# Two attention layers, each followed by a routed mixture-of-experts feed-forward block

A Trainium2 kernel in Tile, and a series of changes to it. Each change is traced through the code, then its result is given.

The kernel keeps the residual `xs` in SBUF and runs layer 0 attention over 16 units of one batch and four heads, each unit taking 16 half-steps of a software timetable that `at`, `later` and `tick` keep. Queries and keys are split into high and low float32r parts in `big`, in four pair slots of RA, RB, LA and LB; `coarse` finds a row maximum, which enters the score matmul as an extra contraction row. TensorE writes scores into PSUM banks, ScalarE applies Exp, VectorE and GpSimd accumulate denominators, and `den` and `outproj` normalise and add into `xs`. A `Route` picks experts, scatters rows to DRAM sorted by expert, `ffn` runs one expert per 128-row tile, and `combine` gathers the rows back; layer 1 repeats attention on the context and a top-2 route. Tile draws the dependencies and slots from the order in which the code writes the instructions.

## The kernel

This version passes the check below.

~~~python
from contextlib import ExitStack
import numpy as np
import concourse.bass as bass
import concourse.tile as tile
from concourse import mybir
from concourse._compat import with_exitstack
F32 = mybir.dt.float32
F32R = mybir.dt.float32r
I32 = mybir.dt.int32
AF = mybir.ActivationFunctionType
ALU = mybir.AluOpType
AX = mybir.AxisListType
PSUM = bass.MemoryType.PSUM
DRAM = bass.MemoryType.DRAM
B, S, D = 4, 512, 128
H, DH = 16, 64
CK = 32
NT = S // 128
NE = 8
EPS = 1e-5
GROUPS = ((0, 1), (2, 3))
_C = {}
_n = 0
for _k, _w in (
    ("id", 128), ("one", 128), ("u", 128), ("e0", 1), ("e64", 1), ("nhalf", 4),
    ("m16", 16), ("desc", 8), ("tri", 64), ("s128", 20), ("j", 48), ("sel", 128),
):
    _C[_k] = slice(_n, _n + _w)
    _n += _w
C_N = _n
def const_array():
    c = np.zeros((128, C_N), np.float32)
    p = np.arange(128)
    c[:, _C["id"]] = np.eye(128)
    c[:, _C["one"]] = 1.0
    c[:, _C["u"]] = p[:, None] < p[None, :]
    c[0, _C["e0"]] = 1.0
    c[64, _C["e64"]] = 1.0
    for h in range(4):
        c[64 + h, _C["sel"].start + h * CK : _C["sel"].start + (h + 1) * CK] = 1.0
    c[:, _C["nhalf"]] = -0.5
    c[:, _C["m16"]] = (p[:, None] // 8) == np.arange(16)[None]
    c[:, _C["desc"]] = NE - np.arange(NE)
    c[:, _C["tri"]] = (np.arange(NE)[None, :] <= np.arange(NE)[:, None]).reshape(1, 64)
    c[:, _C["s128"]] = 128 * np.arange(20)
    c[:, _C["j"]] = np.arange(48)
    return c
@with_exitstack
def tile_block(
    ctx, tc, x, ctx_in, lmg, lmb, llg, llb, Wq, Wkv, Wout, rw, rb, w1, w2,
    wq1, wkv1, wcat, Wr, Wg, Wu, Wd, cst_in, out,
):
    nc = tc.nc
    E = ctx.enter_context
    ET = mybir.EngineType
    pass
    one = E(tc.tile_pool(name="one", bufs=1))
    p2 = E(tc.tile_pool(name="p2", bufs=2))
    dr = E(tc.tile_pool(name="dr", bufs=1, space=DRAM))
    psS = E(tc.tile_pool(name="psS", bufs=3, space=PSUM))
    psC = E(tc.tile_pool(name="psC", bufs=2, space=PSUM))
    psV = E(tc.tile_pool(name="psV", bufs=1, space=PSUM))
    psM = E(tc.tile_pool(name="psM", bufs=2, space=PSUM))
    def bank(pool, tag):
        return pool.tile([128, 512], F32, name=f"ps{tag}", tag=tag)
    now = [0]
    todo = {}
    def at(hs, f, *args):
        assert hs >= now[0]
        todo.setdefault(hs, []).append((lambda: f(*args)) if args else f)
    def later(k, f, *args):
        at(now[0] + k, f, *args)
    def tick():
        q = todo.get(now[0], [])
        while q:
            q.pop(0)()
        todo.pop(now[0], None)
        now[0] += 1
    def drain():
        while todo:
            tick()
    def mm(out, lhsT, rhs, start=True, stop=True):
        nc.tensor.matmul(out, lhsT, rhs, start=start, stop=stop)
    def mm3(out, lhs, rhs, start=True, stop=True):
        mm(out, lhs[0], rhs[0], start, False)
        mm(out, lhs[0], rhs[1], False, False)
        mm(out, lhs[1], rhs[0], False, stop)
    def sub_hi(eng, lo, full, hi):
        eng.tensor_tensor(lo, full, hi.bitcast(F32), ALU.subtract)
    def dup(dst, src):
        nc.sync.dma_start(dst.bitcast(F32), src.bitcast(F32))
    def bc(ap, shape):
        return ap.to_broadcast(shape)
    def layer_norm(dst, src, n):
        st = {}
        def stats():
            t = p2.tile([128, NT, 6], F32, name="ln_st", tag="ln_st")
            mv = p2.tile([128, NT, 2], F32, name="ln_mv", tag="ln_mv")
            for i in range(n):
                nc.vector.bn_stats(t[:, i, :], src[:, i, :])
            for i in range(n):
                nc.vector.bn_aggr(mv[:, i, :], t[:, i, :])
            ve = p2.tile([128, NT], F32, name="ln_ve", tag="ln_ve")
            nc.vector.tensor_scalar(ve[:, :n], mv[:, :n, 1], EPS, None, ALU.add)
            rs = p2.tile([128, NT], F32, name="ln_rs", tag="ln_rs")
            nc.gpsimd.tensor_tensor(rs[:, :n], ve[:, :n], nhalf[:, :n], ALU.pow)
            st["mv"], st["rs"] = mv, rs
        def apply():
            mv, rs = st["mv"], st["rs"]
            for i in range(n):
                nc.vector.tensor_scalar(
                    dst[:, i, :], src[:, i, :], mv[:, i, 0:1], rs[:, i : i + 1],
                    ALU.subtract, ALU.mult,
                )
        return stats, apply
    def transposed(z, pool, tag):
        ps = bank(pool, tag)
        for i in range(NT):
            nc.tensor.transpose(ps[:, i * 128 : (i + 1) * 128], z[:, i, :], ident)
        return ps
    xs = one.tile([128, B * NT, 128], F32, name="xs")
    cst = one.tile([128, C_N - 128], F32, name="cst")
    def load_x(b):
        nc.sync.dma_start(xs[:, b * NT : (b + 1) * NT, :], x[b].rearrange("(t p) d -> p t d", p=128))
    load_x(0)
    nc.sync.dma_start(cst, cst_in[:, : C_N - 128])
    ident, ones, nhalf = cst[:, _C["id"]], cst[:, _C["one"]], cst[:, _C["nhalf"]]
    ones32 = ones[:, 0:32]
    gb = one.tile([128, 4], F32, name="gb")
    for i, p in enumerate((llg, llb, lmg, lmb)):
        nc.sync.dma_start(gb[:, i : i + 1], p.rearrange("(p o) -> p o", o=1))
    rws = one.tile([128, NE], F32, name="rws")
    rbs = one.tile([128, NE], F32, name="rbs")
    wrs = one.tile([128, NE], F32, name="wrs")
    wo = one.tile([128, 8, 128], F32, name="wo")
    selm = one.tile([128, 128], F32R, name="selm")
    wp = one.tile([128, 6144], F32R, name="wp", tag="wp")
    whi = wp[:, 0:3072].rearrange("p (i c) -> p i c", i=3)
    wlo = wp[:, 3072:6144].rearrange("p (i c) -> p i c", i=3)
    Wt = [(whi[:, i, :], wlo[:, i, :]) for i in range(3)]
    NS = 4
    big = one.tile([128, NS * 4096], F32R, name="big")
    stk = big.rearrange("p (s k i c) -> p s k i c", s=NS, k=4, i=2)
    RA, RB, LA, LB = ([stk[:, s, k] for s in range(NS)] for k in range(4))
    Ahi = one.tile([128, B, H, CK], F32R, name="Ahi")
    Alo = one.tile([128, B, H, CK], F32R, name="Alo")
    vcz = [one.tile([128, H, DH], F32, name=f"vcz{i}") for i in range(2)]
    vcd = dr.tile([B, CK, H, DH], F32, name="vcd")
    with tc.tile_pool(name="raw", bufs=1) as raw:
        wraw = raw.tile([128, 3, 1024], F32, name="wraw")
        cx = raw.tile([128, 1, 128], F32, name="cx")
        sraw = raw.tile([128, 128], F32, name="sraw")
        nc.sync.dma_start(sraw, cst_in[:, _C["sel"]])
        srcs = (Wq, Wkv[:, 0:1024], Wkv[:, 1024:2048])
        for i in (0, 1):
            nc.scalar.dma_start(wraw[:, i, :], srcs[i])
        nc.scalar.dma_start(cx[:, 0, :], ctx_in.rearrange("b k d -> (b k) d"))
        nc.scalar.dma_start(wraw[:, 2, :], srcs[2])
        nc.scalar.dma_start(wo, Wout.rearrange("(p r) d -> r p d", r=128))
        for b in range(1, B):
            load_x(b)
        nc.sync.dma_start(rws, rw)
        nc.sync.dma_start(rbs, rb.partition_broadcast(128))
        nc.sync.dma_start(wrs, Wr)
        for v in vcz:
            nc.gpsimd.memset(v, 0.0)
        def split_w(i):
            nc.scalar.copy(whi[:, i, :], wraw[:, i, :])
            sub_hi(nc.vector if i == 0 else nc.gpsimd, wlo[:, i, :], wraw[:, i, :], whi[:, i, :])
        lat, V, mcx = {}, {}, {}
        def prep_batch(b):
            z = one.tile([128, NT, 128], F32, name="lnz", tag="lnz")
            n1 = layer_norm(z, xs[:, b * NT : (b + 1) * NT, :], NT)
            n2 = layer_norm(z, z, NT)
            st = {}
            def tr():
                st["ps"] = transposed(z, psM, "m")
            def ev():
                st["lf"] = one.tile([128, 512], F32, name="latf", tag="latf")
                nc.vector.tensor_scalar(st["lf"], st["ps"], gb[:, 0:1], gb[:, 1:2], ALU.mult, ALU.add)
                hi = p2.tile([128, 512], F32R, name="lathi", tag="lathi")
                lo = p2.tile([128, 512], F32R, name="latlo", tag="latlo")
                nc.scalar.copy(hi, st["lf"])
                lat[b] = (hi, lo)
            def lo_():
                hi, lo = lat[b]
                sub_hi(nc.vector, lo, st["lf"], hi)
            return [n1[0], n1[1], n2[0], n2[1], tr, ev, lo_]
        def proj_q(b, pr):
            s = (b * 8 + pr) % NS
            sl = slice(pr * 128, pr * 128 + 128)
            ra, rb_ = RA[s], RB[s]
            ps = bank(psM, "m")
            mm3(ps, (Wt[0][0][:, sl], Wt[0][1][:, sl]), lat[b])
            nc.scalar.copy(ra[0:64, 0, :], ps[0:64, :])
            nc.scalar.copy(ra[64:128, 1, :], ps[64:128, :])
            dup(ra[64:128, 0, :], ra[0:64, 0, :])
            dup(ra[0:64, 1, :], ra[64:128, 1, :])
            def lo():
                sub_hi(nc.vector, rb_[0:64, 0, :], ps[0:64, :], ra[0:64, 0, :])
                sub_hi(nc.vector, rb_[64:128, 1, :], ps[64:128, :], ra[64:128, 1, :])
            later(1, lo)
        def proj_k(b, pr):
            s = (b * 8 + pr) % NS
            sl = slice(pr * 128, pr * 128 + 128)
            la, lb = LA[s], LB[s]
            ps = bank(psM, "m")
            mm3(ps, (Wt[1][0][:, sl], Wt[1][1][:, sl]), lat[b])
            nc.scalar.copy(la[0:64, 0, :], ps[0:64, :])
            nc.scalar.copy(la[64:128, 1, :], ps[64:128, :])
            dup(lb[0:64, 0, :], la[0:64, 0, :])
            dup(lb[64:128, 1, :], la[64:128, 1, :])
            def lo():
                sub_hi(nc.vector, la[64:128, 0, :], ps[0:64, :], la[0:64, 0, :])
                sub_hi(nc.vector, la[0:64, 1, :], ps[64:128, :], la[64:128, 1, :])
            later(1, lo)
        def proj_v(b, g, hh):
            if hh == 0:
                V[(b, g)] = p2.tile([128, NT, 256], F32, name="V", tag="V")
            v = V[(b, g)]
            ps = bank(psM, "m")
            sl = slice(g * 256, g * 256 + 256)
            for i in range(2):
                ts = slice((hh * 2 + i) * 128, (hh * 2 + i) * 128 + 128)
                mm3(
                    ps[:, i * 256 : i * 256 + 256],
                    (lat[b][0][:, ts], lat[b][1][:, ts]),
                    (Wt[2][0][:, sl], Wt[2][1][:, sl]),
                )
            nc.scalar.copy(v[:, hh * 2 : hh * 2 + 2, :].rearrange("p a c -> p (a c)"), ps)
        def prep_ctx():
            cn = raw.tile([128, 1, 128], F32, name="cn")
            for f in layer_norm(cn, cx, 1):
                f()
            ps = bank(psM, "m")
            nc.tensor.transpose(ps[:, 0:128], cn[:, 0, :], ident)
            cT = raw.tile([128, 128], F32, name="cT")
            nc.vector.tensor_scalar(cT, ps[:, 0:128], gb[:, 2:3], gb[:, 3:4], ALU.mult, ALU.add)
            ch = raw.tile([128, 128], F32R, name="ch")
            cl = raw.tile([128, 128], F32R, name="cl")
            nc.scalar.copy(ch, cT)
            sub_hi(nc.vector, cl, cT, ch)
            kT = raw.tile([128, 8, 128], F32, name="kTc")
            qT = raw.tile([128, 8, 128], F32, name="wqT")
            for hh in range(2):
                ps = bank(psM, "m")
                for i in range(4):
                    sl = slice((hh * 4 + i) * 128, (hh * 4 + i) * 128 + 128)
                    mm(ps[:, i * 128 : i * 128 + 128], wraw[:, 1, sl], cT)
                nc.scalar.copy(kT[:, hh * 4 : hh * 4 + 4, :].rearrange("p a c -> p (a c)"), ps)
                ps = bank(psC, "c")
                for i in range(4):
                    sl = slice((hh * 4 + i) * 128, (hh * 4 + i) * 128 + 128)
                    nc.tensor.transpose(ps[:, i * 128 : i * 128 + 128], wraw[:, 0, sl], ident)
                nc.vector.tensor_copy(qT[:, hh * 4 : hh * 4 + 4, :].rearrange("p a c -> p (a c)"), ps)
            for gg in range(2):
                for par in range(2):
                    ps = bank(psS, "s")
                    r = slice(par * 64, par * 64 + 64)
                    for i in range(4):
                        mm(ps[:, i * 128 : i * 128 + 128], qT[r, gg * 4 + i, :], kT[r, gg * 4 + i, :])
                    pv = ps.rearrange("p (h b k) -> p h b k", h=4, b=B)
                    hs = slice(gg * 8 + par, gg * 8 + 8, 2)
                    ah = Ahi[:, :, hs, :].rearrange("p b h k -> p h b k")
                    nc.scalar.copy(ah, pv)
                    sub_hi(nc.vector, Alo[:, :, hs, :].rearrange("p b h k -> p h b k"), pv, ah)
            return ch, cl
        def prep_vctx(c):
            vc = raw.tile([128, H * DH], F32, name="vc")
            for hh in range(2):
                ps = bank(psC, "c")
                sl = slice(hh * 512, hh * 512 + 512)
                mm3(ps, c, (Wt[2][0][:, sl], Wt[2][1][:, sl]))
                nc.scalar.copy(vc[:, sl], ps)
            nc.sync.dma_start(vcd.rearrange("b k h d -> (b k) (h d)"), vc)
        def load_vcz(b):
            v = vcz[b % 2]
            for j in range(4):
                nc.sync.dma_start(v[CK * j : CK * j + CK, j::4, :], vcd[b, :, j::4, :])
        def ctx_max(b):
            m = p2.tile([128, H, NT], F32, name="mcx", tag="mcx")
            mcx[b] = m
            def mk(t):
                def f():
                    ps = bank(psC, "c")
                    mm(ps, lat[b][0][:, t * 128 : t * 128 + 128], Ahi[:, b, :, :].rearrange("p h k -> p (h k)"))
                    nc.vector.tensor_reduce(
                        m[:, :, t], ps.rearrange("p (h k) -> p h k", k=CK), AX.X, ALU.max, negate=True
                    )
                return f
            return [mk(t) for t in range(NT)]
        def coarse(b, pr):
            s = (b * 8 + pr) % NS
            s0 = (b * 8 + pr // 2 * 2) % NS
            mc = p2.tile([128, 2, NT], F32, name="mc", tag="mc")
            st = {}
            def mk(i, t):
                def f():
                    ps = bank(psC, "c")
                    mm(ps, RA[s][:, i, t * 128 : t * 128 + 128], LA[s][:, i, :])
                    nc.vector.tensor_reduce(mc[:, i, t : t + 1], ps, AX.X, ALU.max, negate=True)
                return f
            def g0():
                st["m"] = p2.tile([128, 2, NT], F32, name="mm", tag="mm")
                nc.vector.tensor_tensor(st["m"], mc, mcx[b][:, pr * 2 : pr * 2 + 2, :], ALU.min)
            def g1():
                ps = bank(psM, "m")
                nc.tensor.transpose(ps[0:8, 0:128], st["m"].rearrange("p a t -> p (a t)"), ident)
                mT = p2.tile([8, 128], F32R, name="mT", tag="mT")
                nc.scalar.copy(mT, ps[0:8, 0:128])
                if pr % 2 == 0:
                    dup(RB[s][64:66, 0, :], mT)
                else:
                    dup(RB[s][64:65, 0, :], mT[0:4, :])
                    dup(RB[s0][66:68, 0, :], mT)
                dup(RB[s][0:1, 1, :], mT[4:8, :])
            return [mk(i, t) for i in range(2) for t in range(NT)] + [g0, g1]
        acc, osb, P4, half, psvs = {}, {}, {}, {}, {}
        def s_tile(b, pr, i, kt):
            s = (b * 8 + pr) % NS
            ps = bank(psS, "s")
            ks = slice(kt * 128, kt * 128 + 128)
            mm(ps, LA[s][:, i, ks], RA[s][:, i, :], True, False)
            r = slice(0, 65) if i == 0 else slice(0, 128)
            mm(ps, LB[s][r, i, ks], RB[s][r, i, :], False, True)
            P = pP.tile([128, 512], F32, name="P", tag="P")
            nc.scalar.activation(P, ps, AF.Exp, scale=DH ** -0.5)
            return P
        def ctx_tile(b, g):
            s0 = (b * 8 + g * 2) % NS
            ps = bank(psS, "s")
            ah = Ahi[:, b, g * 4 : g * 4 + 4, :].rearrange("p h k -> p (h k)")
            al = Alo[:, b, g * 4 : g * 4 + 4, :].rearrange("p h k -> p (h k)")
            mm3(ps, (ah, al), lat[b], True, False)
            mm(ps, selm[64:68, :], RB[s0][64:68, 0, :], False, True)
            P = p2.tile([128, 512], F32, name="P4", tag="P4")
            nc.scalar.activation(P, ps, AF.Exp, scale=DH ** -0.5)
            P4[(b, g)] = P
        def accum(b, h, kt, P):
            k = (b, h)
            if kt % 2 == 0:
                half[k] = P
            elif kt == 1:
                a = pA.tile([128, 512], F32, name="acc", tag="acc")
                nc.vector.tensor_tensor(a, half[k], P, ALU.add)
                acc[k] = a
            else:
                a = acc[k]
                nc.gpsimd.tensor_tensor(half[k], half[k], P, ALU.add)
                nc.gpsimd.tensor_tensor(a, a, half[k], ALU.add)
        def av(b, pr, kt, Ps):
            v = V[(b, pr // 2)]
            if kt == 0:
                psvs[(b, pr)] = bank(psV, "v")
            psv = psvs[(b, pr)]
            for i in range(2):
                hh = (pr % 2) * 2 + i
                mm(psv[i * 64 : i * 64 + 64, :], v[:, kt, hh * 64 : hh * 64 + 64], Ps[i], kt == 0, False)
            for i in range(2):
                accum(b, pr * 2 + i, kt, Ps[i])
            if kt == 3:
                p4 = P4[(b, pr // 2)]
                mm(psv, vcz[b % 2][:, pr * 2 : pr * 2 + 2, :].rearrange("p h d -> p (h d)"), p4, False, True)
                o = pO.tile([128, 512], F32, name="osb", tag="osb")
                nc.scalar.copy(o, psv)
                osb[(b, pr)] = o
                for i in range(2):
                    h = pr * 2 + i
                    j = slice(CK * (h % 4), CK * (h % 4) + CK)
                    a = acc[(b, h)]
                    nc.gpsimd.tensor_tensor(a[j, :], a[j, :], p4[j, :], ALU.add)
        def den(b, g):
            ps = bank(psM, "m")
            for j in range(4):
                mm(ps[32 * j : 32 * j + 32, :], ones32, acc.pop((b, g * 4 + j)))
            r = one.tile([128, 512], F32, name="rec", tag="rec")
            nc.scalar.copy(r, ps)
            def rc(c):
                sl = slice(c * 128, c * 128 + 128)
                nc.vector.reciprocal(r[:, sl], r[:, sl])
            for c in range(4):
                later(1 + c, rc, c)
            R = [p2.tile([128, 512], F32, name="R", tag="R") for _ in range(2)]
            def spread():
                for pp in range(2):
                    for i in range(2):
                        for d in range(2):
                            o = i * 64 + d * 32
                            q0 = (pp * 2 + i) * 32
                            nc.sync.dma_start(R[pp][o : o + 32, :], r[q0 : q0 + 32, :])
            later(4, spread)
            def mul(pp):
                o = osb[(b, g * 2 + pp)]
                nc.vector.tensor_tensor(o, o, R[pp], ALU.mult)
            later(8, mul, 0)
            later(9, mul, 1)
        def outproj(b, g):
            ps = bank(psM, "m")
            for t in range(NT):
                for pp in range(2):
                    o = osb[(b, g * 2 + pp)]
                    mm(ps[:, t * 128 : t * 128 + 128], o[:, t * 128 : t * 128 + 128], wo[:, g * 2 + pp, :],
                       pp == 0, pp == 1)
            xt = xs[:, b * NT : (b + 1) * NT, :].rearrange("p t d -> p (t d)")
            later(1, lambda: nc.vector.tensor_tensor(xt, ps, xt, ALU.add))
        st0 = prep_batch(0)
        st0[0]()
        st0[1]()
        st0[2]()
        split_w(0)
        for f in st0[3:]:
            f()
        proj_q(0, 0)
        drain()
        split_w(1)
        proj_k(0, 0)
        nc.vector.tensor_copy(selm, sraw)
        e0, zc = cst[:, _C["e0"]], cst[:, 1:2]
        nc.vector.tensor_copy(stk[0:64, :, 3, 1, :], bc(e0[0:64, :, None], [64, NS, 512]))
        nc.vector.tensor_copy(stk[64:65, :, 3, 0, :], bc(ones[64:65, 0:1, None], [1, NS, 512]))
        nc.scalar.copy(stk[0:64, :, 1, 1, :], bc(cst[64:128, 0:1, None], [64, NS, 512]))
        drain()
        cpar = prep_ctx()
        split_w(2)
        prep_vctx(cpar)
    pO = E(tc.tile_pool(name="pO", bufs=4))
    pP = E(tc.tile_pool(name="pP", bufs=10))
    pA = E(tc.tile_pool(name="pA", bufs=6))
    sm = E(tc.tile_pool(name="sm", bufs=1))
    bufs, scat = {}, {}
    zero = pP.tile([128, 512], F32, name="zero", tag="P")[:, 0:128]
    nc.vector.memset(zero, 0.0)
    def mkbuf(key, ntl):
        xd = dr.tile([ntl * 128, 128], F32, name=f"xd{key}")
        yd = dr.tile([ntl * 128, 128], F32, name=f"yd{key}")
        nc.sync.dma_start(xd.rearrange("(j p) d -> p j d", p=128), bc(zero[:, None, :], [128, ntl, 128]))
        bufs[key], scat[key] = (xd, yd), []
    class Route:
        def __init__(self, key, bs, w, bias, topk):
            self.key, self.bs, self.w, self.bias, self.topk = key, bs, w, bias, topk
            self.n = len(bs) * NT
            self.ntl = self.n * topk + NE - 1
            self.z = {}
            self.ready = False
            self.lg = sm.tile([128, self.n, NE], F32, name=f"lg{key}", tag="lg", bufs=2)
        def logits(self, b):
            z = sm.tile([128, NT, 128], F32, name="zr", tag="zr", bufs=2)
            self.z[b] = z
            s, a = layer_norm(z, xs[:, b * NT : (b + 1) * NT, :], NT)
            st = {}
            def tr():
                ps = transposed(z, psM, "m")
                st["zT"] = pP.tile([128, 512], F32, name="zT", tag="P")
                nc.scalar.copy(st["zT"], ps)
            def lg():
                ps = bank(psM, "m")
                for t in range(NT):
                    mm(ps[:, t * NE : t * NE + NE], st["zT"][:, t * 128 : t * 128 + 128], self.w)
                i = self.bs.index(b) * NT
                dst = self.lg[:, i : i + NT, :]
                pl = ps[:, 0 : NT * NE].rearrange("p (t e) -> p t e", e=NE)
                if self.bias is None:
                    nc.vector.tensor_copy(dst, pl)
                else:
                    nc.vector.tensor_tensor(dst, pl, bc(self.bias[:, None, :], [128, NT, NE]), ALU.add)
            return [s, a, tr, lg]
        def top(self, src):
            n = self.n
            desc = bc(cst[:, None, _C["desc"]], [128, n, NE])
            m = sm.tile([128, n, 1], F32, name="mx", tag="mx", bufs=2)
            nc.vector.tensor_reduce(m[:, :, 0], src, AX.X, ALU.max)
            q = sm.tile([128, n, NE], F32, name="q", tag="q", bufs=2)
            nc.vector.tensor_tensor(q, src, bc(m, [128, n, NE]), ALU.is_equal)
            nc.vector.tensor_tensor(q, q, desc, ALU.mult)
            k = sm.tile([128, n, 1], F32, name="k", tag="k", bufs=2)
            nc.vector.tensor_reduce(k[:, :, 0], q, AX.X, ALU.max)
            O = sm.tile([128, n, NE], F32, name="O", tag="O", bufs=2)
            nc.vector.tensor_tensor(O, q, bc(k, [128, n, NE]), ALU.is_equal)
            return m, O
        def choose(self):
            n, lg = self.n, self.lg
            m1, O1 = self.top(lg)
            self.Os = [O1]
            if self.topk == 1:
                ex = sm.tile([128, n, NE], F32, name="ex", tag="q", bufs=2)
                nc.vector.tensor_tensor(ex, lg, bc(m1, [128, n, NE]), ALU.subtract)
                nc.scalar.activation(ex, ex, AF.Exp)
                self.ex = ex
                self.Ot = O1
            else:
                l2 = sm.tile([128, n, NE], F32, name="l2", tag="l2")
                nc.vector.scalar_tensor_tensor(l2, O1, -3.0e38, lg, ALU.mult, ALU.add)
                m2, O2 = self.top(l2)
                self.Os.append(O2)
                d = sm.tile([128, n], F32, name="dl", tag="dl")
                nc.vector.tensor_tensor(d, m2[:, :, 0], m1[:, :, 0], ALU.subtract)
                nc.scalar.activation(d, d, AF.Exp)
                self.ex = d
                self.Ot = sm.tile([128, n, NE], F32, name="Ot", tag="Ot")
                nc.vector.tensor_tensor(self.Ot, O1, O2, ALU.add)
        def counts(self):
            n, cur, k = self.n, self.Ot, 1
            while k < n:
                nxt = sm.tile([128, n, NE], F32, name="C", tag="C", bufs=2)
                nc.vector.tensor_copy(nxt[:, 0:k, :], cur[:, 0:k, :])
                nc.vector.tensor_tensor(nxt[:, k:n, :], cur[:, k:n, :], cur[:, 0 : n - k, :], ALU.add)
                cur, k = nxt, k * 2
            ex = sm.tile([128, n, NE], F32, name="Cx", tag="Cx")
            nc.vector.tensor_tensor(ex, cur, self.Ot, ALU.subtract)
            ps = bank(psM, "m")
            fl = lambda a: a.rearrange("p t e -> p (t e)")
            mm(ps[:, 0 : n * NE], cst[:, _C["u"]], fl(self.Ot), True, False)
            mm(ps[:, 0 : n * NE], ones, fl(ex), False, True)
            mm(ps[:, n * NE : n * NE + NE], ones, cur[:, n - 1, :])
            self.ps = sm.tile([128, (n + 1) * NE], F32, name="cn", tag="cn")
            nc.scalar.copy(self.ps, ps[:, 0 : (n + 1) * NE])
        def weights(self):
            n = self.n
            if self.topk == 1:
                s = sm.tile([128, n], F32, name="ws", tag="ws")
                nc.vector.tensor_reduce(s, self.ex, AX.X, ALU.add)
                w = one.tile([128, n], F32, name=f"w{self.key}")
                nc.vector.reciprocal(w, s)
                self.wts = [w]
            else:
                s = sm.tile([128, n], F32, name="ws", tag="ws")
                nc.vector.tensor_scalar(s, self.ex, 1.0, None, ALU.add)
                wa = one.tile([128, n], F32, name=f"wa{self.key}")
                wb = one.tile([128, n], F32, name=f"wb{self.key}")
                nc.vector.reciprocal(wa, s)
                nc.vector.tensor_tensor(wb, wa, self.ex, ALU.mult)
                self.wts = [wa, wb]
        def places(self):
            n, ntl, ps = self.n, self.ntl, self.ps
            cnt = sm.tile([128, NE, 1], F32, name="cnt", tag="cnt")
            nc.vector.tensor_copy(cnt[:, :, 0], ps[:, n * NE : n * NE + NE])
            g = sm.tile([128, NE, n], F32, name="g", tag="l2")
            s128 = cst[:, None, _C["s128"]][:, :, 0:n]
            nc.vector.tensor_tensor(g, bc(cnt, [128, NE, n]), bc(s128, [128, NE, n]), ALU.is_gt)
            nt = sm.tile([128, 1, NE], F32, name="nt", tag="nt")
            nc.vector.tensor_reduce(nt[:, 0, :], g, AX.X, ALU.add)
            g2 = sm.tile([128, NE, NE], F32, name="g2", tag="g2")
            tri = cst[:, _C["tri"]].rearrange("p (a b) -> p a b", b=NE)
            nc.vector.tensor_tensor(g2, bc(nt, [128, NE, NE]), tri, ALU.mult)
            end = sm.tile([128, 1, NE], F32, name="end", tag="end")
            nc.vector.tensor_reduce(end[:, 0, :], g2, AX.X, ALU.add)
            base = sm.tile([128, 1, NE], F32, name="base", tag="base")
            nc.vector.tensor_tensor(base, end, nt, ALU.subtract)
            nc.vector.tensor_scalar(base, base, 128.0, None, ALU.mult)
            rk = sm.tile([128, n, NE], F32, name="rk", tag="Cx")
            pr = ps[:, 0 : n * NE].rearrange("p (t e) -> p t e", e=NE)
            nc.vector.tensor_tensor(rk, pr, bc(base, [128, n, NE]), ALU.add)
            self.pos = []
            for i, O in enumerate(self.Os):
                w = sm.tile([128, n, NE], F32, name="pw", tag="q", bufs=2)
                nc.vector.tensor_tensor(w, rk, O, ALU.mult)
                pf = sm.tile([128, n], F32, name="pf", tag="pf")
                nc.vector.tensor_reduce(pf, w, AX.X, ALU.add)
                pi = one.tile([128, n], I32, name=f"pos{self.key}{i}")
                nc.vector.tensor_copy(pi, pf)
                self.pos.append(pi)
            te = pP.tile([128, 512], F32, name="te", tag="P")[0:1, 0 : ntl * NE].rearrange("p (j e) -> p j e", e=NE)
            jj = cst[0:1, _C["j"]][:, 0:ntl, None]
            nc.vector.tensor_tensor(te, bc(end[0:1], [1, ntl, NE]), bc(jj, [1, ntl, NE]), ALU.is_le)
            tf = sm.tile([1, ntl], F32, name="tf", tag="tf")
            nc.vector.tensor_reduce(tf, te, AX.X, ALU.add)
            self.ti = one.tile([1, ntl], I32, name=f"ti{self.key}")
            nc.vector.tensor_scalar(self.ti, tf, float(NE - 1), None, ALU.min)
        def scatter(self, t):
            key = self.key
            for pi in self.pos:
                ins = nc.gpsimd.indirect_dma_start(
                    out=bufs[key][0], out_offset=bass.IndirectOffsetOnAxis(ap=pi[:, t : t + 1], axis=0),
                    in_=self.z[self.bs[t // NT]][:, t % NT, :], in_offset=None,
                ).ins
                tc.declare_no_dep(ins, group=key, reason="no two scatters of a group write the same row")
                tc.add_to_no_dep_group(key, ins)
                scat[key].append(ins)
            if t == self.n - 1:
                self.ready = True
    def ffn(r, wh, wl, wd, F, ticks):
        _, es = nc.values_load_multi_w_load_instructions(
            r.ti[0:1, :], engines=[mybir.EngineType.PE], min_val=0, max_val=NE - 1,
            skip_runtime_bounds_check_because="the expert number is clamped to 0..7 where it is computed",
        )
        xd, yd = bufs[r.key]
        nch = F // 128
        LD = 4
        xt, xT, act, aTs = {}, {}, {}, {}
        ring = p2.tile([128, 4, 2, 128], F32R, name="ring", tag="V")
        def load(j):
            if j < r.ntl and j % LD == 0:
                m = min(LD, r.ntl - j)
                xt[j // LD] = t = pP.tile([128, LD, 128], F32, name="xt", tag="P")
                ld = nc.sync.dma_start(
                    t[:, 0:m, :], xd[j * 128 : (j + m) * 128, :].rearrange("(j p) d -> p j d", p=128)
                ).ins
                for ins in scat[r.key]:
                    tc.add_manual_dep(
                        ld, ins.name,
                        mybir.DependencyInfo(mybir.DependencyClass.Sync, mybir.DependencyReason.DATA),
                        reason="a tile's rows may come from any of the scatters",
                    )
        def X(j):
            if j >= r.ntl:
                return
            ps = bank(psM, "m")
            nc.tensor.transpose(ps[:, 0:128], xt[j // LD][:, j % LD, :], ident)
            xh, xl = ring[:, j % 4, 0, :], ring[:, j % 4, 1, :]
            nc.scalar.copy(xh, ps[:, 0:128])
            sub_hi(nc.vector, xl, ps[:, 0:128], xh)
            xT[j] = (xh, xl)
        def Hs(j):
            e, xx = es[j], xT.pop(j)
            if 2 * F > 512:
                h = [bank(psS, "s"), bank(psC, "c")]
            else:
                h = [bank(psS, "s")]
            for c, ps in enumerate(h):
                mm3(ps, xx, (wh(e, c), wl(e, c)))
            a = h[0][:, 0:F]
            g = h[1] if len(h) == 2 else h[0][:, F : 2 * F]
            th = pP.tile([128, 512], F32, name="th", tag="P")[:, 0:F]
            nc.scalar.activation(th, a, AF.Tanh, scale=0.5)
            nc.vector.scalar_tensor_tensor(th, th, 1.0, a, ALU.add, ALU.mult)
            nc.vector.scalar_tensor_tensor(th, th, 0.5, g, ALU.mult, ALU.mult)
            act[j] = th
        def T(j):
            if not 0 <= j < r.ntl:
                return
            th = act.pop(j)
            ps = bank(psM, "m")
            for c in range(nch):
                nc.tensor.transpose(ps[:, c * 128 : c * 128 + 128], th[:, c * 128 : c * 128 + 128], ident)
            aT = pP.tile([128, 512], F32, name="aT", tag="P")[:, 0:F]
            nc.scalar.copy(aT, ps[:, 0:F])
            aTs[j] = aT
        def Y(j):
            if not 0 <= j < r.ntl:
                return
            aT = aTs.pop(j)
            py = bank(psV, "v")
            for c in range(nch):
                mm(py[:, 0:128], aT[:, c * 128 : c * 128 + 128], wd(es[j], c), c == 0, c == nch - 1)
            y = pO.tile([128, 512], F32, name="y", tag="osb")[:, 0:128]
            nc.scalar.copy(y, py[:, 0:128])
            nc.sync.dma_start(yd[j * 128 : j * 128 + 128, :], y)
        load(0)
        load(4)
        X(0)
        X(1)
        for j in range(r.ntl + 2):
            load(j + 8)
            if j < r.ntl:
                Hs(j)
            T(j - 1)
            X(j + 2)
            Y(j - 2)
    def combine(r, b, t):
        i = r.bs.index(b) * NT + t
        xt = xs[:, b * NT + t, :]
        for pi, w in zip(r.pos, r.wts):
            yg = pA.tile([128, 512], F32, name="yg", tag="acc")[:, 0:128]
            nc.gpsimd.indirect_dma_start(
                out=yg, out_offset=None, in_=bufs[r.key][1],
                in_offset=bass.IndirectOffsetOnAxis(ap=pi[:, i : i + 1], axis=0),
            )
            later(3, lambda yg=yg, w=w: nc.vector.scalar_tensor_tensor(
                xt, yg, w[:, i : i + 1], xt, ALU.mult, ALU.add))
    Mh = Ahi.rearrange("p b h k -> p b (h k)")
    Ml = Alo.rearrange("p b h k -> p b (h k)")
    VW = [vcz[b // 2][:, (b % 2) * 8 : (b % 2) * 8 + 8, :].rearrange("p a c -> p (a c)") for b in range(B)]
    m16 = bc(cst[:, _C["m16"]][:, :, None], [128, H, CK])
    def prep_l1():
        st = {}
        fs = []
        def a():
            t = one.tile([128, NT, 128], F32, name="l1in", tag="lnz")
            st["cx"], st["wq"], st["wc"], st["wk"] = t[:, 0], t[:, 1], t[:, 2], t[:, 3, 0:16]
            nc.sync.dma_start(st["cx"], ctx_in.rearrange("b k d -> (b k) d"))
            nc.sync.dma_start(st["wq"], wq1)
            nc.sync.dma_start(st["wk"], wkv1)
            nc.sync.dma_start(st["wc"], wcat)
        def b_():
            ps = bank(psM, "m")
            nc.tensor.transpose(ps[:, 0:128], st["cx"], ident)
            nc.tensor.transpose(ps[:, 128:256], st["wq"], ident)
            st["cT"] = one.tile([128, 512], F32, name="cT1", tag="rec")
            nc.scalar.copy(st["cT"][:, 0:256], ps[:, 0:256])
            wt = st["cT"][:, 256:512].rearrange("p (i h c) -> p i h c", i=2, c=8)
            for i in range(2):
                nc.vector.tensor_copy(wt[:, i], bc(st["wk"][:, None, i * 8 : i * 8 + 8], [128, 16, 8]))
        def c():
            ps = bank(psM, "m")
            for i in range(2):
                mm(ps[:, i * 128 : i * 128 + 128], st["cT"][:, 256 + i * 128 : 384 + i * 128], st["cT"][:, 0:128])
            kv = one.tile([128, 512], F32, name="kv1", tag="latf")[:, 0:256]
            nc.scalar.copy(kv, ps[:, 0:256])
            st["kv"] = kv.rearrange("p (a b k) -> p a b k", a=2, b=B)
        fs += [a, None, b_, None, c, None]
        def d(b, i):
            bd = pA.tile([128, H, CK], F32, name="bd", tag="acc")
            nc.vector.tensor_tensor(bd, bc(st["kv"][:, i, b, None, :], [128, H, CK]), m16, ALU.mult)
            st[("bd", i, b)] = bd
        def e(b):
            ps = bank(psM, "m")
            mm(ps, st["cT"][:, 128:256], st[("bd", 0, b)].rearrange("p h k -> p (h k)"))
            nc.scalar.copy(Mh[:, b], ps)
            sub_hi(nc.vector, Ml[:, b], ps, Mh[:, b])
        def f(b):
            ps = bank(psM, "m")
            bd = st[("bd", 1, b)]
            for j in range(4):
                mm(ps[:, j * 128 : j * 128 + 128], bd[:, j * 4 : j * 4 + 4, :].rearrange("p h k -> p (h k)"), st["wc"])
            nc.scalar.copy(VW[b], ps)
        for b in range(B):
            fs += [lambda b=b: d(b, 0), lambda b=b: d(b, 1), lambda b=b: e(b), lambda b=b: f(b)]
        return fs
    def attn1_prep(b):
        st = {}
        z = pA.tile([128, NT, 128], F32, name="z1", tag="acc")
        s, a = layer_norm(z, xs[:, b * NT : (b + 1) * NT, :], NT)
        def tr():
            st["ps"] = transposed(z, psM, "m")
            zh = p2.tile([128, 512], F32R, name="zh", tag="lathi")
            nc.scalar.copy(zh, st["ps"])
            zl = p2.tile([128, 512], F32R, name="zl", tag="latlo")
            sub_hi(nc.vector, zl, st["ps"], zh)
            st["z"] = (zh, zl)
        return st, [s, a, tr, None]
    def attn1_tile(st, b, t):
        ts = slice(t * 128, t * 128 + 128)
        q = {}
        def s():
            q["s"] = bank(psS, "s")
            mm3(q["s"], (st["z"][0][:, ts], st["z"][1][:, ts]), (Mh[:, b], Ml[:, b]))
        def mx():
            s3 = q["s"].rearrange("p (h k) -> p h k", k=CK)
            q["m"] = sm.tile([128, H, 1], F32, name="mx1", tag="mx1", bufs=2)
            nc.vector.tensor_reduce(q["m"][:, :, 0], s3, AX.X, ALU.max)
            q["P"] = pP.tile([128, H, CK], F32, name="P1", tag="P")
            nc.vector.tensor_tensor(q["P"], s3, bc(q["m"], [128, H, CK]), ALU.subtract)
            nc.scalar.activation(q["P"], q["P"], AF.Exp, scale=8.0 ** -0.5)
        def su():
            d = sm.tile([128, H, 1], F32, name="sm1", tag="sm1", bufs=2)
            nc.vector.tensor_reduce(d[:, :, 0], q["P"], AX.X, ALU.add)
            rc = sm.tile([128, H, 1], F32, name="rc1", tag="rc1", bufs=2)
            nc.vector.reciprocal(rc, d)
            nc.gpsimd.tensor_tensor(q["P"], q["P"], bc(rc, [128, H, CK]), ALU.mult)
        def tr():
            ps = bank(psM, "m")
            Pf = q["P"].rearrange("p h k -> p (h k)")
            for j in range(4):
                nc.tensor.transpose(ps[:, j * 128 : j * 128 + 128], Pf[:, j * 128 : j * 128 + 128], ident)
            q["T"] = pP.tile([128, 512], F32, name="PT", tag="P")
            nc.scalar.copy(q["T"], ps)
        def o():
            q["o"] = bank(psV, "v")
            for j in range(4):
                mm(q["o"][:, 0:128], q["T"][:, j * 128 : j * 128 + 128], VW[b][:, j * 128 : j * 128 + 128], j == 0, j == 3)
            xt = xs[:, b * NT + t, :]
            nc.vector.tensor_tensor(xt, q["o"][:, 0:128], xt, ALU.add)
        return [(0, s), (1, mx), (3, su), (5, tr), (6, o)]
    we = {}
    def experts_space():
        we["t"] = t = one.tile([128, 6144], F32, name="we", tag="wp")
        we["stg"] = [t[:, 4096 + i * 1024 : 5120 + i * 1024] for i in range(2)]
    def split_to(hi, lo, raw_, eng):
        nc.scalar.copy(hi, raw_)
        sub_hi(eng, lo, raw_, hi)
    def w1_load(e):
        nc.sync.dma_start(we["stg"][e % 2], w1[e])
    def w1_split(e):
        o = e * 2048
        split_to(big[:, o : o + 1024], big[:, o + 1024 : o + 2048], we["stg"][e % 2], nc.gpsimd if e < 4 else nc.vector)
    def w2_load():
        for e in range(0, NE, 4):
            nc.sync.dma_start(
                we["t"][:, e * 512 : e * 512 + 2048].rearrange("p (e c d) -> p e c d", e=4, c=4),
                w2[e : e + 4].rearrange("e (c p) d -> p e c d", p=128),
            )
    def wgu_load(e):
        nc.sync.dma_start(we["stg"][e % 2][:, 0:256], Wg[e])
        nc.sync.dma_start(we["stg"][e % 2][:, 256:512], Wu[e])
    def wgu_split(e):
        o = e * 1024
        split_to(big[:, o : o + 512], big[:, o + 512 : o + 1024], we["stg"][e % 2][:, 0:512], nc.vector)
    def wd_load():
        nc.sync.dma_start(we["t"][:, 0:2048].rearrange("p (e c d) -> p e c d", e=NE, c=2), Wd.rearrange("e (c p) d -> p e c d", p=128))
    units = [(b, g) for b in range(B) for g in range(4)]
    def U(u):
        return units[u] if 0 <= u < len(units) else None
    for i, bs in enumerate(GROUPS):
        mkbuf(f"0{i}", len(bs) * NT + NE - 1)
        mkbuf(f"1{i}", 2 * len(bs) * NT + NE - 1)
    load_vcz(0)
    proj_v(0, 0, 0)
    proj_v(0, 0, 1)
    for f in ctx_max(0) + coarse(0, 0):
        f()
    drain()
    r0 = [Route(f"0{i}", bs, rws, rbs, 1) for i, bs in enumerate(GROUPS)]
    def run_at(h, fs, step=1):
        for i, f in enumerate(fs):
            if f is not None:
                at(h + i * step, f)
        return h + len(fs) * step
    pend = []
    base = now[0]
    def slot(u):
        cur, nx, nx2, pv, pv2 = U(u), U(u + 1), U(u + 2), U(u - 1), U(u - 2)
        h0 = base + u * 16
        if pv2:
            at(h0 + 4, outproj, *pv2)
        if pv:
            at(h0 + 8, den, *pv)
        if u == 0:
            for i, pr in enumerate((1, 2, 3)):
                at(h0 + i * 3, proj_q, 0, pr)
                at(h0 + i * 3 + 1, proj_k, 0, pr)
                for k, f in enumerate(coarse(0, pr)):
                    at(h0 + 3 + k // 4 if i == 0 else h0 + 3 + i * 4 + k // 2, f)
            at(h0 + 5, proj_v, 0, 1, 0)
            at(h0 + 14, proj_v, 0, 1, 1)
        elif nx:
            b, g = nx
            at(h0 + 0, proj_q, b, g * 2 + 1)
            at(h0 + 1, proj_k, b, g * 2 + 1)
            for h, f in zip((0, 1, 2, 2, 3, 3, 4, 5, 5, 6), coarse(b, g * 2)):
                at(h0 + h, f)
            for h, f in zip((6, 7, 8, 9, 9, 10, 11, 12, 12, 13), coarse(b, g * 2 + 1)):
                at(h0 + h, f)
            at(h0 + 3, proj_v, b, g, 0)
            at(h0 + 14, proj_v, b, g, 1)
            if g == 0:
                at(h0 + 6, load_vcz, b)
        if nx2:
            b, g = nx2
            if g == 0:
                for h, f in zip((0, 1, 2, 3, 5, 6, 7), prep_batch(b)):
                    at(h0 + h, f)
                for h, f in zip((11, 13, 14, 15), ctx_max(b)):
                    at(h0 + h, f)
            at(h0 + 10, proj_q, b, g * 2)
            at(h0 + 12, proj_k, b, g * 2)
    def route_tail(r, h, gap):
        h = run_at(h, [r.choose, r.counts, r.weights, None, r.places, None], 1)
        for t in range(r.n):
            at(h + t * gap, r.scatter, t)
        return h + r.n * gap
    for u in range(len(units)):
        slot(u)
        h0 = base + u * 16
        if u == 8:
            run_at(h0, r0[0].logits(0), 2)
        if u == 11:
            run_at(h0, r0[0].logits(1), 2)
        if u == 12:
            route_tail(r0[0], h0 + 2, 4)
        if u == 15:
            at(h0, experts_space)
            at(h0, w2_load)
            for e in range(4):
                at(h0 + e * 4, w1_load, e)
                at(h0 + e * 4 + 3, w1_split, e)
        b, g = units[u]
        for n in range(8):
            pp, kt = divmod(n, 4)
            pr = g * 2 + pp
            if n == 3:
                ctx_tile(b, g)
            Ps = [s_tile(b, pr, i, kt) for i in range(2)]
            pend.append((b, pr, kt, Ps))
            tick()
            if len(pend) > 1:
                av(*pend.pop(0))
            tick()
    while pend:
        av(*pend.pop(0))
    drain()
    outproj(*units[14])
    den(*units[15])
    drain()
    outproj(*units[15])
    drain()
    for b in GROUPS[1]:
        for f in r0[1].logits(b):
            f()
    route_tail(r0[1], now[0], 0)
    drain()
    for e in range(4, 8):
        w1_load(e)
        w1_split(e)
    def wh0(e, c):
        return big[:, bass.ds(e * 2048 + c * 512, 512)]
    def wl0(e, c):
        return big[:, bass.ds(e * 2048 + 1024 + c * 512, 512)]
    def wd0(e, c):
        return we["t"][:, bass.ds(e * 512 + c * 128, 128)]
    def wh1(e, c):
        return big[:, bass.ds(e * 1024, 512)]
    def wl1(e, c):
        return big[:, bass.ds(e * 1024 + 512, 512)]
    def wd1(e, c):
        return we["t"][:, bass.ds(e * 256 + c * 128, 128)]
    for f in prep_l1():
        if f:
            f()
    ffn(r0[0], wh0, wl0, wd0, 512, 0)
    def second(i):
        r = Route(f"1{i}", GROUPS[i], wrs, None, 2)
        for b in r.bs:
            for t in range(NT):
                combine(r0[i], b, t)
            drain()
            st, fs = attn1_prep(b)
            for f in fs:
                if f:
                    f()
            h = now[0]
            for t in range(NT):
                for k, f in attn1_tile(st, b, t):
                    at(h + t * 2 + k, f)
            drain()
            for f in r.logits(b):
                f()
        route_tail(r, now[0], 0)
        drain()
        return r
    def finish(i):
        for b in GROUPS[i]:
            for t in range(NT):
                combine(r1[i], b, t)
            drain()
            nc.sync.dma_start(out[b].rearrange("(t p) d -> p t d", p=128), xs[:, b * NT : (b + 1) * NT, :])
    r1 = [second(0)]
    ffn(r0[1], wh0, wl0, wd0, 512, 0)
    wd_load()
    for e in range(NE):
        wgu_load(e)
        wgu_split(e)
    r1.append(second(1))
    ffn(r1[0], wh1, wl1, wd1, 256, 0)
    finish(0)
    ffn(r1[1], wh1, wl1, wd1, 256, 0)
    finish(1)
    drain()
_INS = [
    "x", "ctx_1024", "L0_xattn_ln_m_g", "L0_xattn_ln_m_b", "L0_xattn_ln_l_g", "L0_xattn_ln_l_b",
    "L0_xattn_Wq", "L0_xattn_Wkv", "L0_xattn_Wout", "L0_ffn_router_w", "L0_ffn_router_b", "L0_ffn_w1",
    "L0_ffn_w2", "L1_xattn_w_q", "L1_xattn_w_kv", "L1_xattn_w_concat", "L1_ffn_Wr", "L1_ffn_Wg",
    "L1_ffn_Wu", "L1_ffn_Wd",
]
def kernel(**inputs):
    import concourse.bacc as _bacc
    from concourse.bass_utils import run_bass_kernel_spmd as _run
    nc = _bacc.Bacc("TRN2", target_bir_lowering=False, num_devices=1)
    arrays, args = {}, []
    for name in _INS:
        a = np.ascontiguousarray(inputs[name])
        arrays[f"in_{name}_dram"] = a
        args.append(nc.dram_tensor(f"in_{name}_dram", a.shape, mybir.dt.from_np(a.dtype), kind="ExternalInput").ap())
    c = const_array()
    arrays["in_const_dram"] = c
    args.append(nc.dram_tensor("in_const_dram", c.shape, F32, kind="ExternalInput").ap())
    args.append(nc.dram_tensor("out_0_dram", (B, S, D), F32, kind="ExternalOutput").ap())
    with tile.TileContext(nc) as tc:
        tile_block(tc, *args)
    r = _run(nc, [arrays], core_ids=[0])
    return r.results[0]["out_0_dram"]
~~~

## The check

Each version is built for the chip and then run in the instruction-level simulator with its race detector on. The run must end, and the outputs must be finite and agree with the reference within bounds. A version can fail by a data race (a PSUM bank conflict among them), a semaphore race, a deadlock, NaN or inf, wrong values, a read of memory that it has not written, or a refusal by the build. The simulator fills memory that was never written with NaN and refuses most reads of bytes that still belong to an earlier tile. Tile gives a tile its slot at its first write; tiles of one tag take their slots in the order in which the code first writes them, while other ready work may be reordered; a deadlock over slots is found when the kernel is built.

## Change 1, to the kernel above

~~~diff
--- before.py
+++ after.py
@@ -685,7 +685,7 @@
             ps = bank(psM, "m")
             nc.tensor.transpose(ps[:, 0:128], st["cx"], ident)
             nc.tensor.transpose(ps[:, 128:256], st["wq"], ident)
-            st["cT"] = one.tile([128, 512], F32, name="cT1", tag="rec")
+            st["cT"] = pA.tile([128, 512], F32, name="cT1", tag="acc")
             nc.scalar.copy(st["cT"][:, 0:256], ps[:, 0:256])
             wt = st["cT"][:, 256:512].rearrange("p (i h c) -> p i h c", i=2, c=8)
             for i in range(2):
@@ -819,7 +819,7 @@
                 at(h0 + i * 3, proj_q, 0, pr)
                 at(h0 + i * 3 + 1, proj_k, 0, pr)
                 for k, f in enumerate(coarse(0, pr)):
-                    at(h0 + 3 + k // 4 if i == 0 else h0 + 3 + i * 4 + k // 2, f)
+                    at(h0 + 2 + i * 4 + k // 2, f)
             at(h0 + 5, proj_v, 0, 1, 0)
             at(h0 + 14, proj_v, 0, 1, 1)
         elif nx:
~~~

The change takes cT1 from pA's acc tag instead of one's rec tag, and gives coarse(0, pr) a uniform timetable in slot 0, at h0 + 2 + i * 4 + k // 2. Two things are to be checked: whether cT1 and the bd tiles of prep_l1 fit the six acc slots, and whether coarse(0, 1) writes RB[s0][66:68, 0, :] before ctx_tile(0, 0) reads it.

`pA` has `bufs=6`. In `prep_l1`, cT1 is first written in `b_` and last read in `e(3)`. For each batch `d(b, 0)` and `d(b, 1)` write two bd tiles, and `e(b)` and `f(b)` read them before the next batch's `d`. Three of the six acc slots are live at a time, so they fit.

For pair 1, i is 0 and k runs from 0 to 9: the matmuls fall at h0+2 to h0+5, and `g0` and `g1` at h0+6. Each n makes two ticks, so `ctx_tile(b, g)` at n == 3 is written after h0+5 and before h0+6. It reads `RB[s0][64:68, 0, :]`, while rows 66:68 are first written at h0+6.

A second fault is met before that. `proj_k(0, 1)` runs at h0+1, and `later(1, lo)` appends `lo` to h0+2 behind two coarse matmuls already queued there. The first takes all 128 partitions of `LA[s][:, i, :]` in slot 1 of `big`; rows 64:128 come from `lo`. Half-step h0+2 precedes n == 3, so this read meets unwritten bytes first.

Verdict: it reads memory that it has not written, or goes out of bounds.

Result: the version read memory that it had not written, or went out of bounds.

~~~text
RuntimeError: Attempt to read data for sbuf tensor big_90 (id: 15) accessed memory that's partially uninitialized
~~~

## Change 2, to the kernel above

~~~diff
--- before.py
+++ after.py
@@ -685,7 +685,7 @@
             ps = bank(psM, "m")
             nc.tensor.transpose(ps[:, 0:128], st["cx"], ident)
             nc.tensor.transpose(ps[:, 128:256], st["wq"], ident)
-            st["cT"] = one.tile([128, 512], F32, name="cT1", tag="rec")
+            st["cT"] = pA.tile([128, 512], F32, name="cT1", tag="acc")
             nc.scalar.copy(st["cT"][:, 0:256], ps[:, 0:256])
             wt = st["cT"][:, 256:512].rearrange("p (i h c) -> p i h c", i=2, c=8)
             for i in range(2):
@@ -877,8 +877,8 @@
             tick()
     while pend:
         av(*pend.pop(0))
+    outproj(*units[14])
     drain()
-    outproj(*units[14])
     den(*units[15])
     drain()
     outproj(*units[15])
~~~

The change takes cT1 from pA's acc tag instead of one's rec tag, and calls outproj(*units[14]) before the first drain() after the attention loop instead of after it. Two things are to be checked: whether both osb tiles of units[14] have been multiplied by R before outproj reads them, and whether cT1 can hold an acc slot while the bd tiles take theirs.

`units[14]` is (3, 2), which is pairs 4 and 5. `slot(15)` has h0 = base + 240, so `at(h0 + 8, den, *pv)` runs `den` at base + 248. Inside it, `later(8, mul, 0)` and `later(9, mul, 1)` fall at base + 256 and base + 257. The loop makes 16 × 16 ticks and leaves `now[0]` at base + 256, with half-steps through base + 255 done; `av` makes no tick.

Both `mul` calls are therefore still in `todo` when `outproj(*units[14])` is called. Its matmuls read `osb[(3, 4)]` and `osb[(3, 5)]` as copied from `psv`, undivided by the softmax denominator. The `drain()` behind it multiplies the tiles after they were read, and Tile keeps that order. `xs` of batch 3 receives unnormalised sums for heads 8 to 11.

cT1 is live from `b_` to `e(3)`, and each batch's two bd tiles are read by `e(b)` and `f(b)` before the next pair is written. That is three of six acc slots, so this place holds. The undivided sums reach `out[3]`.

Verdict: it gives wrong values.

Result: the version gave wrong values.

~~~text
output 0 (4, 512, 128): relative error 1.003e+00 (under 2e-2 is asked for); farthest at (3, 361, 59): -48.110931396484375 for 9.799895286560059
~~~

## Change 3, to the kernel above

~~~diff
--- before.py
+++ after.py
@@ -246,7 +246,7 @@
                 ps = bank(psM, "m")
                 for i in range(4):
                     sl = slice((hh * 4 + i) * 128, (hh * 4 + i) * 128 + 128)
-                    mm(ps[:, i * 128 : i * 128 + 128], wraw[:, 1, sl], cT)
+                    mm3(ps[:, i * 128 : i * 128 + 128], (Wt[1][0][:, sl], Wt[1][1][:, sl]), (ch, cl))
                 nc.scalar.copy(kT[:, hh * 4 : hh * 4 + 4, :].rearrange("p a c -> p (a c)"), ps)
                 ps = bank(psC, "c")
                 for i in range(4):
@@ -259,11 +259,11 @@
                     r = slice(par * 64, par * 64 + 64)
                     for i in range(4):
                         mm(ps[:, i * 128 : i * 128 + 128], qT[r, gg * 4 + i, :], kT[r, gg * 4 + i, :])
-                    pv = ps.rearrange("p (h b k) -> p h b k", h=4, b=B)
+                    pv = ps.rearrange("p (h b k) -> p b h k", h=4, b=B)
                     hs = slice(gg * 8 + par, gg * 8 + 8, 2)
-                    ah = Ahi[:, :, hs, :].rearrange("p b h k -> p h b k")
-                    nc.scalar.copy(ah, pv)
-                    sub_hi(nc.vector, Alo[:, :, hs, :].rearrange("p b h k -> p h b k"), pv, ah)
+                    nc.scalar.copy(Ahi[:, :, hs, :].rearrange("p b h k -> p h b k"), ps.rearrange("p (h b k) -> p h b k", h=4, b=B))
+                    for b in range(B):
+                        sub_hi(nc.vector, Alo[:, b, hs, :], pv[:, b], Ahi[:, b, hs, :])
             return ch, cl
         def prep_vctx(c):
             vc = raw.tile([128, H * DH], F32, name="vc")
~~~

The change computes kT in prep_ctx with mm3 on split weights and split context, and writes Alo in one subtraction per batch instead of one over all batches. Two things are to be checked: whether Wt[1], ch and cl are complete when mm3 reads them, and whether pv[:, b], Ahi[:, b, hs, :] and Alo[:, b, hs, :] name the same heads and keys.

`split_w(1)` fills all 1024 columns of `whi[:, 1, :]` and `wlo[:, 1, :]` before `proj_k(0, 0)`, which precedes `prep_ctx`. In `prep_ctx`, `nc.scalar.copy(ch, cT)` and `sub_hi(nc.vector, cl, cT, ch)` stand above the hh loop. Tile makes each matmul wait for these writes. `mm3` leaves out the low-by-low product, as it already does in `proj_k`. The four groups of a bank run one after another, three matmuls each on their own 128 columns. The Trainium skill's page "PSUM — Partial Sum Buffer" states that the first matmul of a group clears written-bits over the bank and leaves data, so finished groups keep their sums.

The product of block i lies in columns i * 128 to i * 128 + 127 of `ps`, ordered by batch and key. Its head is 2 * (gg * 4 + i) + par, and `hs` lists gg * 8 + par + 2i, the same four heads. `pv[:, b]` is indexed by h and k at column h * 128 + b * 32 + k; `Ahi[:, b, hs, :]` and `Alo[:, b, hs, :]` have the same two dimensions, 4 by 32. The copy fills all of `Ahi` for these heads first, and four subtractions cover the four batches.

Verdict: it passes the check.

Result: the version passed the check.

## Change 4, to the kernel above

~~~diff
--- before.py
+++ after.py
@@ -903,46 +903,60 @@
         return big[:, bass.ds(e * 1024 + 512, 512)]
     def wd1(e, c):
         return we["t"][:, bass.ds(e * 256 + c * 128, 128)]
-    for f in prep_l1():
-        if f:
-            f()
-    ffn(r0[0], wh0, wl0, wd0, 512, 0)
+    h = now[0]
+    run_at(h, prep_l1(), 1)
+    hb = base + 17 * 16 + 8
+    run_at(max(hb - 8, h), r0[1].logits(2), 2)
+    e_ = run_at(hb, r0[1].logits(3), 1)
+    route_tail(r0[1], e_, 1)
+    ffn(r0[0], wh0, wl0, wd0, 512, 2)
+    while not r0[1].ready:
+        tick()
     def second(i):
-        r = Route(f"1{i}", GROUPS[i], wrs, None, 2)
-        for b in r.bs:
+        bs = GROUPS[i]
+        r1.append(Route(f"1{i}", bs, wrs, None, 2))
+        r = r1[i]
+        h = now[0] + 2
+        for b in bs:
             for t in range(NT):
-                combine(r0[i], b, t)
-            drain()
-            st, fs = attn1_prep(b)
-            for f in fs:
-                if f:
-                    f()
-            h = now[0]
-            for t in range(NT):
-                for k, f in attn1_tile(st, b, t):
-                    at(h + t * 2 + k, f)
-            drain()
-            for f in r.logits(b):
-                f()
-        route_tail(r, now[0], 0)
-        drain()
-        return r
-    def finish(i):
-        for b in GROUPS[i]:
-            for t in range(NT):
-                combine(r1[i], b, t)
-            drain()
-            nc.sync.dma_start(out[b].rearrange("(t p) d -> p t d", p=128), xs[:, b * NT : (b + 1) * NT, :])
-    r1 = [second(0)]
-    ffn(r0[1], wh0, wl0, wd0, 512, 0)
+                at(h + t, combine, r0[i], b, t)
+            hp = h + 8
+            def go(b=b):
+                st, fs = attn1_prep(b)
+                h1 = run_at(now[0], fs, 1)
+                for t in range(NT):
+                    for k, f in attn1_tile(st, b, t):
+                        at(h1 + t * 2 + k, f)
+                at(h1 + 8 + 6, lambda: run_at(now[0], r.logits(b), 1))
+                done[b] = h1 + 8 + 6 + 6
+                if b == bs[-1]:
+                    at(done[b], lambda: route_tail(r, now[0], 1))
+            at(hp, go)
+            h = hp + 4
+    done = {}
+    r1 = []
+    second(0)
+    ffn(r0[1], wh0, wl0, wd0, 512, 2)
+    second(1)
     wd_load()
     for e in range(NE):
         wgu_load(e)
         wgu_split(e)
-    r1.append(second(1))
-    ffn(r1[0], wh1, wl1, wd1, 256, 0)
+    while not r1[0].ready:
+        tick()
+    ffn(r1[0], wh1, wl1, wd1, 256, 1)
+    while not r1[1].ready:
+        tick()
+    def finish(i):
+        h = now[0]
+        for b in GROUPS[i]:
+            for t in range(NT):
+                at(h, combine, r1[i], b, t)
+                h += 1
+            at(h + 4, lambda b=b: nc.sync.dma_start(
+                out[b].rearrange("(t p) d -> p t d", p=128), xs[:, b * NT : (b + 1) * NT, :]))
     finish(0)
-    ffn(r1[1], wh1, wl1, wd1, 256, 0)
+    ffn(r1[1], wh1, wl1, wd1, 256, 1)
     finish(1)
     drain()
 _INS = [
~~~

The change queues prep_l1, r0[1]'s routing, second and finish by half-step, and replaces several drain() calls with loops on ready. Two things are to be checked: whether r0[1] is routed and scattered once, before its ffn, and whether the calls to tick emit prep_l1, second(0) and second(1) so that Mh, Ml and VW precede attn1_tile and zr slots come free.

`route_tail(r0[1], now[0], 0)` and its `drain()` still stand ahead of the new code, so `r0[1]` is scattered and `ready` is True before a second routing of it is queued. `while not r0[1].ready:` makes no tick, and nothing in `ffn` calls `tick`: its loop calls `load`, `Hs`, `T`, `X` and `Y`. With N = `now[0]` = base + 277, `second(0)` and `second(1)` both start from N.

`while not r1[0].ready:` then emits them interleaved. The repeated routing's zr tiles are released by its scatters, ending at N+20. `go` runs at N+10 for batches 0 and 2 and at N+22 for 1 and 3; zr is first written 19 later. At N+29 `z[0]` of `r1[0]` and `z[2]` of `r1[1]` take both slots. At N+41 `z[1]` waits.

`z[0]` is freed by scatters behind `choose`, which reads batch 1's logits, made from `z[1]`. `z[2]` is freed by scatters that need `z[3]`, written after `z[1]`. The circle closes.

Also, batch 2's first `s` at N+14 precedes `e(2)` at N+16, so it takes stale `Mh`; the build stops over slots before that is computed.

Verdict: it deadlocks.

Result: the version deadlocked.

~~~text
DeadlockException: Deadlock detected!
Tile zr_7384 (needed by I-7414, InstTensorScalarPtr from kernel.py::111) is waiting for a slot of tag 'zr' (without tag= or offset=, a tile's tag is its name) of pool 'sm' (bufs=2); all of that tag's slots are held by zr_7122, zr_7123.
If the tiles on a line above must be live at the same time, raise bufs= for their tag or give some of them another tag.
  line 981, in kernel: with tile.TileContext(nc) as tc:
~~~

## Change 5, on top of change 3

~~~diff
--- before.py
+++ after.py
@@ -166,7 +166,7 @@
             nc.gpsimd.memset(v, 0.0)
         def split_w(i):
             nc.scalar.copy(whi[:, i, :], wraw[:, i, :])
-            sub_hi(nc.vector if i == 0 else nc.gpsimd, wlo[:, i, :], wraw[:, i, :], whi[:, i, :])
+            sub_hi(nc.vector, wlo[:, i, :], wraw[:, i, :], whi[:, i, :])
         lat, V, mcx = {}, {}, {}
         def prep_batch(b):
             z = one.tile([128, NT, 128], F32, name="lnz", tag="lnz")
@@ -653,9 +653,12 @@
             load(j + 8)
             if j < r.ntl:
                 Hs(j)
+            if ticks == 2:
+                tick()
             T(j - 1)
             X(j + 2)
             Y(j - 2)
+            tick()
     def combine(r, b, t):
         i = r.bs.index(b) * NT + t
         xt = xs[:, b * NT + t, :]
@@ -685,7 +688,7 @@
             ps = bank(psM, "m")
             nc.tensor.transpose(ps[:, 0:128], st["cx"], ident)
             nc.tensor.transpose(ps[:, 128:256], st["wq"], ident)
-            st["cT"] = one.tile([128, 512], F32, name="cT1", tag="rec")
+            st["cT"] = pA.tile([128, 512], F32, name="cT1", tag="acc")
             nc.scalar.copy(st["cT"][:, 0:256], ps[:, 0:256])
             wt = st["cT"][:, 256:512].rearrange("p (i h c) -> p i h c", i=2, c=8)
             for i in range(2):
@@ -765,14 +768,14 @@
     def experts_space():
         we["t"] = t = one.tile([128, 6144], F32, name="we", tag="wp")
         we["stg"] = [t[:, 4096 + i * 1024 : 5120 + i * 1024] for i in range(2)]
-    def split_to(hi, lo, raw_, eng):
+    def split_to(hi, lo, raw_):
         nc.scalar.copy(hi, raw_)
-        sub_hi(eng, lo, raw_, hi)
+        sub_hi(nc.gpsimd, lo, raw_, hi)
     def w1_load(e):
         nc.sync.dma_start(we["stg"][e % 2], w1[e])
     def w1_split(e):
         o = e * 2048
-        split_to(big[:, o : o + 1024], big[:, o + 1024 : o + 2048], we["stg"][e % 2], nc.gpsimd if e < 4 else nc.vector)
+        split_to(big[:, o : o + 1024], big[:, o + 1024 : o + 2048], we["stg"][e % 2])
     def w2_load():
         for e in range(0, NE, 4):
             nc.sync.dma_start(
@@ -784,7 +787,7 @@
         nc.sync.dma_start(we["stg"][e % 2][:, 256:512], Wu[e])
     def wgu_split(e):
         o = e * 1024
-        split_to(big[:, o : o + 512], big[:, o + 512 : o + 1024], we["stg"][e % 2][:, 0:512], nc.vector)
+        split_to(big[:, o : o + 512], big[:, o + 512 : o + 1024], we["stg"][e % 2][:, 0:512])
     def wd_load():
         nc.sync.dma_start(we["t"][:, 0:2048].rearrange("p (e c d) -> p e c d", e=NE, c=2), Wd.rearrange("e (c p) d -> p e c d", p=128))
     units = [(b, g) for b in range(B) for g in range(4)]
@@ -814,15 +817,7 @@
             at(h0 + 4, outproj, *pv2)
         if pv:
             at(h0 + 8, den, *pv)
-        if u == 0:
-            for i, pr in enumerate((1, 2, 3)):
-                at(h0 + i * 3, proj_q, 0, pr)
-                at(h0 + i * 3 + 1, proj_k, 0, pr)
-                for k, f in enumerate(coarse(0, pr)):
-                    at(h0 + 3 + k // 4 if i == 0 else h0 + 3 + i * 4 + k // 2, f)
-            at(h0 + 5, proj_v, 0, 1, 0)
-            at(h0 + 14, proj_v, 0, 1, 1)
-        elif nx:
+        if nx:
             b, g = nx
             at(h0 + 0, proj_q, b, g * 2 + 1)
             at(h0 + 1, proj_k, b, g * 2 + 1)
@@ -875,19 +870,10 @@
             if len(pend) > 1:
                 av(*pend.pop(0))
             tick()
+    slot(16)
+    slot(17)
     while pend:
         av(*pend.pop(0))
-    drain()
-    outproj(*units[14])
-    den(*units[15])
-    drain()
-    outproj(*units[15])
-    drain()
-    for b in GROUPS[1]:
-        for f in r0[1].logits(b):
-            f()
-    route_tail(r0[1], now[0], 0)
-    drain()
     for e in range(4, 8):
         w1_load(e)
         w1_split(e)
@@ -903,46 +889,60 @@
         return big[:, bass.ds(e * 1024 + 512, 512)]
     def wd1(e, c):
         return we["t"][:, bass.ds(e * 256 + c * 128, 128)]
-    for f in prep_l1():
-        if f:
-            f()
-    ffn(r0[0], wh0, wl0, wd0, 512, 0)
+    h = now[0]
+    run_at(h, prep_l1(), 1)
+    hb = base + 17 * 16 + 8
+    run_at(max(hb - 8, h), r0[1].logits(2), 2)
+    e_ = run_at(hb, r0[1].logits(3), 1)
+    route_tail(r0[1], e_, 1)
+    ffn(r0[0], wh0, wl0, wd0, 512, 2)
+    while not r0[1].ready:
+        tick()
     def second(i):
-        r = Route(f"1{i}", GROUPS[i], wrs, None, 2)
-        for b in r.bs:
+        bs = GROUPS[i]
+        r1.append(Route(f"1{i}", bs, wrs, None, 2))
+        r = r1[i]
+        h = now[0] + 2
+        for b in bs:
             for t in range(NT):
-                combine(r0[i], b, t)
-            drain()
-            st, fs = attn1_prep(b)
-            for f in fs:
-                if f:
-                    f()
-            h = now[0]
-            for t in range(NT):
-                for k, f in attn1_tile(st, b, t):
-                    at(h + t * 2 + k, f)
-            drain()
-            for f in r.logits(b):
-                f()
-        route_tail(r, now[0], 0)
-        drain()
-        return r
-    def finish(i):
-        for b in GROUPS[i]:
-            for t in range(NT):
-                combine(r1[i], b, t)
-            drain()
-            nc.sync.dma_start(out[b].rearrange("(t p) d -> p t d", p=128), xs[:, b * NT : (b + 1) * NT, :])
-    r1 = [second(0)]
-    ffn(r0[1], wh0, wl0, wd0, 512, 0)
+                at(h + t, combine, r0[i], b, t)
+            hp = h + 8
+            def go(b=b):
+                st, fs = attn1_prep(b)
+                h1 = run_at(now[0], fs, 1)
+                for t in range(NT):
+                    for k, f in attn1_tile(st, b, t):
+                        at(h1 + t * 2 + k, f)
+                at(h1 + 8 + 6, lambda: run_at(now[0], r.logits(b), 1))
+                done[b] = h1 + 8 + 6 + 6
+                if b == bs[-1]:
+                    at(done[b], lambda: route_tail(r, now[0], 1))
+            at(hp, go)
+            h = hp + 4
+    done = {}
+    r1 = []
+    second(0)
+    ffn(r0[1], wh0, wl0, wd0, 512, 2)
+    second(1)
     wd_load()
     for e in range(NE):
         wgu_load(e)
         wgu_split(e)
-    r1.append(second(1))
-    ffn(r1[0], wh1, wl1, wd1, 256, 0)
+    while not r1[0].ready:
+        tick()
+    ffn(r1[0], wh1, wl1, wd1, 256, 1)
+    while not r1[1].ready:
+        tick()
+    def finish(i):
+        h = now[0]
+        for b in GROUPS[i]:
+            for t in range(NT):
+                at(h, combine, r1[i], b, t)
+                h += 1
+            at(h + 4, lambda b=b: nc.sync.dma_start(
+                out[b].rearrange("(t p) d -> p t d", p=128), xs[:, b * NT : (b + 1) * NT, :]))
     finish(0)
-    ffn(r1[1], wh1, wl1, wd1, 256, 0)
+    ffn(r1[1], wh1, wl1, wd1, 256, 1)
     finish(1)
     drain()
 _INS = [
~~~

The change queues the tail by half-step, with ticks inside ffn and slot(16) and slot(17), drops slot 0's own branch, and moves cT1 and the split subtractions. Two things are to be checked: whether batch 0's pairs 1 and 2 are projected into RA, RB, LA and LB before coarse and s_tile read them, and whether outproj(*units[15]) updates xs before r0[1].logits(3).

In `slot(0)`, `nx` is (0, 1) and `nx2` is (0, 2), so it projects pair 3 from h0 and pair 4 from h0+10; pair 0 was projected in the prologue. `slot(1)` projects pair 5 from base + 16 and pair 6 from base + 26. Pair slots are the pair number modulo 4, so `RA[2]` is first written by `proj_q(0, 6)` and `RA[1]` by `proj_q(0, 5)`. The three fills of `stk` touch only RB and LB, its indices 1 and 3.

`slot(0)` also queues `coarse(b, g * 2)`, which is pair 2, with its first matmul at h0+0. That matmul reads `RA[2]` and `LA[2]` of `big` in the first tick of n == 0, 26 half-steps before the first write. `ctx_tile(0, 0)`, reading rows 66:68 of `RB[0]`, and `s_tile` of pair 1 are faulty too, but they come at n == 3 and n == 4, after this read.

At the other place, `slot(17)` puts `outproj(*units[15])` at base + 276 and its addition at base + 277. `r0[1].logits(3)` starts at base + 280, so that order holds.

Verdict: it reads memory that it has not written, or goes out of bounds.

Result: the version read memory that it had not written, or went out of bounds.

~~~text
RuntimeError: Attempt to read data for sbuf tensor big_90 (id: 15) accessed memory that's uninitialized
~~~
